# A change to a kernel

A Trainium2 kernel in raw Bass. Each change is traced through the code before it is run; then its result is given, and at the end why.

## The inputs

From the reference program:

~~~python
kernel_name = 'mk_seq_preln_d2_jaxref_r8_393f93'
~~~

The reference program's inputs, by name, type and shape:

~~~text
L0_attn_x: float32 [16, 512, 128]
L0_attn_w_dw: float32 [128, 3]
L0_attn_w_pw: float32 [128, 128]
L0_attn_w_qkv: float32 [384, 128]
L0_attn_w_o: float32 [128, 128]
L0_attn_w_gate: float32 [128, 128]
L0_attn_b_gate: float32 [128]
L0_attn_ln_g: float32 [128]
L0_attn_ln_b: float32 [128]
L0_attn_w_moe_gate: float32 [4, 128]
L0_attn_w1: float32 [4, 512, 128]
L0_attn_b1: float32 [4, 512]
L0_attn_w2: float32 [4, 128, 512]
L0_attn_b2: float32 [4, 128]
L0_ffn_gate_w: float32 [8, 128]
L0_ffn_expert_w1: float32 [8, 128, 256]
L0_ffn_expert_w2: float32 [8, 256, 128]
L0_ffn_ln_gamma: float32 [128]
L0_ffn_ln_beta: float32 [128]
L1_attn_Wq: float32 [128, 128]
L1_attn_Wk: float32 [128, 128]
L1_attn_Wv: float32 [128, 128]
L1_ffn_wr: float32 [128, 8]
L1_ffn_br: float32 [8]
L1_ffn_w1: float32 [8, 128, 512]
L1_ffn_b1: float32 [8, 512]
L1_ffn_w2: float32 [8, 512, 128]
L1_ffn_b2: float32 [8, 128]
~~~

## The kernel

This version passes the check below. Parts that the changes do not touch are left out, as marked.

~~~python
from contextlib import ExitStack
import numpy as np
import concourse.bass as bass
from concourse import mybir
F32 = mybir.dt.float32
F32R = mybir.dt.float32r
BF16 = mybir.dt.bfloat16
I32 = mybir.dt.int32
U32 = mybir.dt.uint32
ALU = mybir.AluOpType
ACT = mybir.ActivationFunctionType
AX = mybir.AxisListType
P = 128
BATCHES = 16
SEQ = 512
CT = SEQ // P
TOKENS = BATCHES * SEQ
TILES = TOKENS // P
HEADS, HD = 16, 8
MOE = 4
MOE_CHUNKS = 512 // P
EXPERTS = 8
LN_EPS = 1e-5
ROW = 260
COL_X, COL_TV, COL_ID = 128, 256, 257
SLOT = 256
# ... lines 27 to 41 left out
        at += n
    return at
NW = _columns()
# ... lines 45 to 51 stand in the diff
        at += n
    return at
NCONST = _const_columns()
def program(nc, x, wsmall, consts, w1t, w2t, wr0, wr1, br2, out):
    rows_dram = [nc.dram_tensor(f"rows{i}", (ROWS, ROW), F32, kind="Internal").ap() for i in range(2)]
    mid_dram = nc.dram_tensor("mid", (TOKENS, P), F32, kind="Internal").ap()
    with ExitStack() as ctx:
        def sb(name, shape, dt=F32):
            return ctx.enter_context(nc.sbuf_tensor(name, shape, dt))
# ... lines 61 to 63 left out
        before = sb("before", [P, P], BF16)
# ... lines 65 to 70 left out
        PS = ctx.enter_context(nc.psum_tensor("PS", [P, 8, 512], F32))
        def w(name):
            a, b = WCOLS[name]
            return W[:, a:b]
        def c(name):
            a, b = CCOLS[name]
            return C[:, a:b]
# ... lines 78 to 82 left out
        with ExitStack() as front, ExitStack() as sems:
            H = front.enter_context(nc.sbuf_tensor("H", [P, TOKENS], F32))
# ... lines 85 to 87 left out
            mixture(sems=sems, H=H, LG=LG, w1t=w1t, w2t=w2t, rows=rows_dram[0], scattered=scattered[0], **slots, **shared)
        clear_semaphores(nc)
        with ExitStack() as sems:
            routed(0, sems=sems, rows=rows_dram[0], weights=wr0, b2=None, dest=mid_dram, stored=stored[0], **slots, **shared)
# ... lines 92 to 98 left out
def after_previous(eng, sem, b, per=1):
    if not (isinstance(b, int) and b == 0):
        eng.wait_ge(sem, b * per)
# ... lines 102 to 104 left out
def setup(nc, sems, wsmall, consts, W, C, X, w, c, PS, before, ones, minus_half, eps, scratch):
    with ExitStack() as ctx:
        sem = lambda n: sems.enter_context(nc.semaphore(n))
        weights_in, consts_in, made = sem("weights_in"), sem("consts_in"), sem("made")
        block = ctx.enter_context(nc.Block())
        @block.sync
        def _(sp):
            sp.dma_start(W[:, :], wsmall).then_inc(weights_in, 16)
            sp.dma_start(C[:, :], consts).then_inc(consts_in, 16)
            sp.wait_ge(weights_in, 16)
            sp.wait_ge(consts_in, 16)
        @block.vector
        def _(dve):
# ... lines 118 to 122 left out
            nc.vector.tensor_copy(before[:, :], c("before"))
            dve.wait_ge(weights_in, 16)
            nc.vector.tensor_scalar(w("b_gate"), w("b_gate"), 0.5, None, ALU.mult)
            nc.vector.tensor_scalar(w("o"), w("o"), 0.5, None, ALU.mult).then_inc(made, 1)
def attention_front(nc, sems, X, w, c, PS, before, ones, minus_half, eps, scratch, H, LG, x):
    with ExitStack() as ctx:
        def sb(name, shape, dt=F32):
            return ctx.enter_context(nc.sbuf_tensor(name, shape, dt))
        def sem(name):
            return sems.enter_context(nc.semaphore("a_" + name))
# ... lines 133 to 137 left out
        carrier = sb("carrier", [P, CT])
        x1c = sb("x1c", [P, SEQ])
        xnT = sb("xnT", [P, SEQ + 2])
# ... lines 141 to 157 stand in the diff
        rdT = spread
        attn = sb("attn", [P, SEQ])
        th = sb("th", [P, SEQ])
# ... lines 161 to 167 left out
        minus_one = sb("minus_one", [P, 1])
        x_in = sem("x_in"); zeroed = sem("zeroed"); act_const = sem("act_const")
        ln1 = sem("ln1"); ln1_stats = sem("ln1_stats"); ve1_done = sem("ve1_done"); rstd1_ready = sem("rstd1_ready")
        xn_ready = sem("xn_ready"); xnT_psum = sem("xnT_psum"); xnT_ready = sem("xnT_ready")
        conv = sem("conv"); pw_psum = sem("pw_psum"); x1_ready = sem("x1_ready")
# ... lines 173 to 179 stand in the diff
        state_psum = sem("state_psum"); state_ready = sem("state_ready")
        den_psum = sem("den_psum"); den_step = sem("den_step"); spread_ready = sem("spread_ready"); rdT_psum = sem("rdT_psum"); rdT_ready = sem("rdT_ready")
        num_psum = sem("num_psum"); attn_ready = sem("attn_ready"); gate_psum = sem("gate_psum")
        wo_psum = sem("wo_psum"); th_ready = sem("th_ready"); x2_step = sem("x2_step")
        x2_psum = sem("x2_psum"); ln2 = sem("ln2"); ln2_stats = sem("ln2_stats"); ve2_done = sem("ve2_done")
        rstd2_ready = sem("rstd2_ready"); z_ready = sem("z_ready"); zT_psum = sem("zT_psum"); h_ready = sem("h_ready")
# ... lines 186 to 200 stand in the diff
            with eng.Fori(0, (BATCHES - 4) // 2) as i:
                for u in range(2):
                    b = i * 2 + (2 + u)
                    steps(b, u, b + 2, b + 1, b + (-1))
            steps(BATCHES - 2, 0, None, BATCHES - 1, BATCHES - 3)
            steps(BATCHES - 1, 1, None, None, BATCHES - 2)
            steps(None, 0, None, None, BATCHES - 1)
        @block.sync
        def _(sp):
            def load(b):
# ... lines 211 to 219 stand in the diff
        def _(pool):
            nc.gpsimd.memset(minus_one[:, :], -1.0).then_inc(act_const, 1)
# ... lines 222 to 224 left out
            nc.gpsimd.memset(vm[:, :, :, :, :], 0.0).then_inc(zeroed, 1)
            def inverse_deviation(b, stats_ready, mean_var, sums, done, result, ready):
                pool.wait_ge(stats_ready, b + 1)
# ... lines 228 to 244 stand in the diff
                    pool.wait_ge(x1_ready, f + 1)
                    if c_ is not None:
                        pool.wait_ge(gate_psum, c_ + 1)
                    nc.gpsimd.tensor_tensor(delta[:, 1 - u, 1:], x1T[:, 1 - u, 1:], x1T[:, 1 - u, 0:SEQ - 1],
                                            ALU.subtract).then_inc(delta_ready, 1)
            stages(pool, steps)
        @block.tensor
        def _(pe):
            def turn_xn(b):
                pe.wait_ge(xn_ready, b + 1)
                after_previous(pe, v_ready, b)
                for t in range(CT):
                    mm = nc.tensor.transpose(PS[:, 0, t * P:(t + 1) * P], xn[:, t, :], ident)
                mm.then_inc(xnT_psum, 1)
            def pointwise(b):
                pe.wait_ge(conv, 3 * b + 3)
# ... lines 261 to 274 stand in the diff
                    mm = nc.tensor.matmul(PS[:, 0, t * P:(t + 1) * P], x1T[:, u, t * P:(t + 1) * P],
                                          w("v"), start=True, stop=True)
                mm.then_inc(v_psum, 1)
            def turn_k(b, u):
                pe.wait_ge(phi_ready, 2 * b + 2)
# ... lines 280 to 298 stand in the diff
                    pe.wait_ge(den_step, 2 * b + 1)
                else:
# ... lines 301 to 321 stand in the diff
                for t in range(CT):
                    mm = nc.tensor.matmul(PS[:, 6, P + t * HEADS:P + (t + 1) * HEADS], prod[:, t * P:(t + 1) * P],
                                          c("heads"), start=False, stop=True, skip_group_check=True)
                mm.then_inc(den_psum, 1)
            def turn_spread(b):
                pe.wait_ge(spread_ready, b + 1)
                after_previous(pe, lg_ready, b)
                for t in range(CT):
                    mm = nc.tensor.transpose(PS[:, 7, t * P:(t + 1) * P], spread[:, t * P:(t + 1) * P], ident)
                mm.then_inc(rdT_psum, 1)
            def gate(b, u):
                pe.wait_ge(rdT_ready, b + 1)
                pe.wait_ge(delta_ready, b + 1)
                nc.tensor.matmul(PS[:, 7, :], w("gate"), delta[:, u, :], start=True, stop=True).then_inc(gate_psum, 1)
            def project_out(b):
                pe.wait_ge(attn_ready, b + 1)
                pe.wait_ge(th_ready, b + 1)
                nc.tensor.matmul(PS[:, 7, :], w("o"), attn[:, :], start=True, stop=True).then_inc(wo_psum, 1)
            def turn_x2(b):
                pe.wait_ge(x2_step, 2 * b + 2)
                for t in range(CT):
                    mm = nc.tensor.transpose(PS[:, 7, t * P:(t + 1) * P], x2T[:, t * P:(t + 1) * P], ident)
                mm.then_inc(x2_psum, 1)
            def turn_z(b):
                pe.wait_ge(z_ready, b + 1)
                for t in range(CT):
                    mm = nc.tensor.transpose(PS[:, 7, t * P:(t + 1) * P], z[:, t, :], ident)
                mm.then_inc(zT_psum, 1)
            def logits(b):
                pe.wait_ge(h_ready, b + 1)
                for t in range(CT):
# ... lines 353 to 402 stand in the diff
            nc.scalar.preload_act_table(ACT.Exp)
            act.wait_ge(act_const, 1)
            act.wait_ge(zeroed, 1)
            def copy_xnT(b):
                act.wait_ge(xnT_psum, b + 1)
                after_previous(act, x1_ready, b)
                nc.scalar.activation(xnT[:, 2:], PS[:, 0, :], ACT.Copy).then_inc(xnT_ready, 1)
                act.wait_ge(xnT_ready, b + 1)
# ... lines 411 to 417 stand in the diff
                    src = PS[:, 0, t * P:(t + 1) * P].rearrange("p (g j m) -> p j g m", j=4, m=HD)
                    ins = nc.scalar.activation(diagonal(vm, u, t), src, ACT.Copy)
# ... lines 420 to 433 stand in the diff
                                     ACT.Copy).then_inc(ktok_ready, 1)
            def spread_out(b):
                act.wait_ge(den_step, 2 * b + 2)
                nc.scalar.activation(spread[:, :].rearrange("p (h m) -> p h m", m=HD),
                                     den[:, 1, :].unsqueeze(2).to_broadcast([P, CT * HEADS, HD]),
                                     ACT.Copy).then_inc(spread_ready, 1)
            def copy_rdT(b):
                act.wait_ge(rdT_psum, b + 1)
                nc.scalar.activation(rdT[:, :], PS[:, 7, :], ACT.Copy).then_inc(rdT_ready, 1)
            def gate_tanh(b):
                act.wait_ge(gate_psum, b + 1)
                nc.scalar.activation(th[:, :], PS[:, 7, :], ACT.Tanh, bias=w("b_gate"), scale=0.5).then_inc(th_ready, 1)
            def scale_h(b):
                act.wait_ge(zT_psum, b + 1)
                nc.scalar.activation(H[:, bass.ds(b * SEQ, SEQ)], PS[:, 7, :], ACT.Identity, bias=w("ln_b"), scale=w("ln_g"))
                nc.scalar.activation(h[:, :], PS[:, 7, :], ACT.Identity, bias=w("ln_b"), scale=w("ln_g")).then_inc(h_ready, 1)
            def copy_logits(b):
# ... lines 451 to 474 stand in the diff
            stages(act, steps)
        @block.vector
        def _(dve):
            def stats(b):
# ... lines 479 to 483 left out
                for t in range(CT):
                    ins = nc.vector.bn_aggr(mv[:, t, :], st[:, t, :])
                ins.then_inc(ln1_stats, 1)
            def normalise(b):
                dve.wait_ge(rstd1_ready, b + 1)
                for t in range(CT):
                    xt = X[:, bass.ds(b * CT + t, 1), :].rearrange("p o d -> p (o d)")
                    ins = nc.vector.tensor_scalar(xn[:, t, :], xt, mv[:, t, 0:1], rstd[:, t:t + 1],
                                                  ALU.subtract, ALU.mult)
                ins.then_inc(xn_ready, 1)
            def convolve(b):
                for k in (1, 2):
                    dve.wait_ge(conv, 3 * b + k)
                    nc.vector.scalar_tensor_tensor(y[:, k % 2, :], xnT[:, k:k + SEQ], w("dw")[:, k:k + 1],
# ... lines 498 to 526 stand in the diff
                dve.wait_ge(state_psum, 3 * b + t + 1)
                nc.vector.tensor_tensor(state[:, t, :], PS[:, 6, 0:P], c("block"), ALU.mult).then_inc(state_ready, 1)
            def invert(b):
                dve.wait_ge(den_psum, b + 1)
# ... lines 531 to 543 stand in the diff
                nc.vector.tensor_tensor(attn[:, :], PS[:, 5, :], rdT[:, :], ALU.mult).then_inc(attn_ready, 1)
            def close(b):
                dve.wait_ge(wo_psum, b + 1)
                dve.wait_ge(th_ready, b + 1)
                nc.vector.scalar_tensor_tensor(x2T[:, :], th[:, :], 1.0, PS[:, 7, :], ALU.add, ALU.mult).then_inc(x2_step, 1)
                dve.wait_ge(x2_step, 2 * b + 1)
                dve.wait_ge(x1_copied, b + 1)
                nc.vector.tensor_tensor(x2T[:, :], x2T[:, :], x1c[:, :], ALU.add).then_inc(x2_step, 1)
            def stats2(b):
# ... lines 553 to 556 left out
                for t in range(CT):
                    ins = nc.vector.bn_aggr(mv2[:, t, :], st2[:, t, :])
                ins.then_inc(ln2_stats, 1)
            def residual2(b):
                nc.vector.tensor_tensor(tokens(X, b), tokens(X, b), PS[:, 7, :].rearrange("p (c d) -> p c d", c=CT),
                                        ALU.add)
            def normalise2(b):
                dve.wait_ge(rstd2_ready, b + 1)
                for t in range(CT):
# ... lines 566 to 614 stand in the diff
        def sb(name, shape, dt=F32):
            return ctx.enter_context(nc.sbuf_tensor("m_" + name, shape, dt))
        def sem(name):
            return sems.enter_context(nc.semaphore("m_" + name))
# ... lines 619 to 624 left out
        gate = sb("gate", [P, TILES, MOE])
# ... lines 626 to 637 left out
        parts = sem("parts")
# ... lines 639 to 644 left out
        block = ctx.enter_context(nc.Block())
        ident = c("ident")
        N = MOE * MOE_CHUNKS
        routing = Routing(0, ctx, nc, sems, X, w, c, PS, before, ones, minus_half, eps, scratch, rows, slot_row, slot_expert,
# ... lines 649 to 701 left out
        def _(pe):
# ... lines 703 to 730 left out
            def back(b, e):
# ... lines 732 to 734 left out
                for t in range(CT):
                    mm = nc.tensor.matmul(PS[:, 7, t * P:(t + 1) * P], oe[:, e % 2, t * P:(t + 1) * P], ident,
                                          is_transpose=True, start=(e == 0 and t == 0), stop=(e == MOE - 1),
                                          skip_group_check=True)
# ... lines 739 to 812 left out
        def _(dve):
# ... lines 814 to 836 left out
            def split_rows(b, v):
                rows = H[:, bass.ds(b * SEQ, SEQ)]
# ... lines 839 to 882 left out
class Routing:
    def __init__(self, layer, ctx, nc, sems, X, w, c, PS, before, ones, minus_half, eps, scratch, rows, slot_row, slot_expert,
                 bank, scattered, x_ready):
        self.layer, self.nc, self.X, self.c, self.before, self.ones = layer, nc, X, c, before, ones
        self.minus_half, self.eps, self.scratch, self.rows = minus_half, eps, scratch, rows
# ... lines 888 to 890 left out
        self.bias = w("br1")
        self.bank = PS[:, bank, :]
        def sb(name, shape, dt=F32):
            return ctx.enter_context(nc.sbuf_tensor(f"r{layer}_" + name, shape, dt))
        def sem(name):
            return sems.enter_context(nc.semaphore(f"r{layer}_" + name))
# ... lines 897 to 944 left out
        self.exp_ready = sem("exp_ready")
# ... lines 946 to 982 left out
        scores = self.bank[:, 0:CT * EXPERTS].rearrange("p (t e) -> p t e", t=CT)
# ... lines 984 to 1102 left out
            mm = nc.tensor.transpose(self.bank[:, t * P:(t + 1) * P], self.row[:, u, t, 0:P], self.c("ident"))
# ... lines 1104 to 1143 left out
def routed(layer, nc, sems, X, w, c, PS, before, ones, minus_half, eps, scratch, rows, weights, b2, dest, slot_row, slot_expert, stored):
    chunks = (2, 4)[layer]
    B1 = 2 * chunks * P
    with ExitStack() as ctx:
        def sb(name, shape, dt=F32):
            return ctx.enter_context(nc.sbuf_tensor(f"f{layer}_" + name, shape, dt))
        def sem(name):
            return sems.enter_context(nc.semaphore(f"f{layer}_" + name))
# ... lines 1152 to 1174 left out
        block = ctx.enter_context(nc.Block())
        ident = c("ident")
# ... lines 1177 to 1185 left out
        def since(s, n):
            return not isinstance(s, int) or s >= n
# ... lines 1188 to 1269 left out
        def _(act):
# ... lines 1271 to 1287 left out
            def gate(s, u, turn):
# ... lines 1289 to 1292 left out
                for a in range(2):
                    ins = nc.scalar.activation(y[:, v, a, :], PS[:, 6 + v, a * P:(a + 1) * P], ACT.Copy,
                                               scale=row[:, u, a, COL_TV:COL_TV + 1])
# ... lines 1296 to 1307 left out
        def _(dve):
# ... lines 1309 to 1317 left out
            def statistics(s, u):
# ... lines 1319 to 1327 left out
                for a in range(2):
                    ins = nc.vector.bn_aggr(mv[:, v, a, :], st[:, v, a, :])
                ins.then_inc(mv_ready, 1)
            def close(s, u):
                v = u % 2
                dve.wait_ge(mv_ready, s + 1)
                for a in range(2):
                    ins = nc.vector.scalar_tensor_tensor(centred[:, v, a, :], y[:, v, a, :], mv[:, v, a, 0:1], w("gamma"),
# ... lines 1336 to 1340 left out
                for a in range(2):
                    ins = nc.vector.scalar_tensor_tensor(res[:, u, a, :], centred[:, v, a, :], rstd[:, v, a:a + 1],
# ... lines 1343 to 1355 left out
def softmax_attention(nc, sems, X, w, c, PS, before, ones, minus_half, eps, scratch, mid, rows, slot_row, slot_expert, scattered):
    with ExitStack() as ctx:
        def sb(name, shape, dt=F32):
            return ctx.enter_context(nc.sbuf_tensor("s_" + name, shape, dt))
        def sem(name):
            return sems.enter_context(nc.semaphore("s_" + name))
# ... lines 1362 to 1382 left out
        block = ctx.enter_context(nc.Block())
        ident = c("ident")
# ... lines 1385 to 1399 left out
        def steps(eng, *which):
            return lambda b, u, turn: [lambda step=step: step(eng, b, u, turn) for step in which]
# ... lines 1402 to 1426 left out
        def _(pe):
            nc.tensor.matmul(PS[:, 1, 0:P], w("q1"), w("k1"), start=True, stop=True).then_inc(qk_psum, 1)
            def f(b, u):
# ... lines 1430 to 1435 left out
                def project():
# ... lines 1437 to 1445 left out
            def a(b, u, nxt, sent):
# ... lines 1447 to 1463 left out
                def weigh(t):
# ... lines 1465 to 1497 left out
        def _(act):
# ... lines 1499 to 1510 left out
            def a(b, u, nxt, sent):
                def exps(t):
# ... lines 1513 to 1536 left out
        def _(dve):
            dve.wait_ge(qk_psum, 1)
            nc.vector.tensor_copy(qk[:, :], PS[:, 1, 0:P]).then_inc(qk_ready, 1)
            def f(b, u):
                def stats():
# ... lines 1542 to 1545 left out
                    for t in range(CT):
                        ins = nc.vector.bn_aggr(mv[:, t, :], st[:, t, :])
                    ins.then_inc(ln_stats, 1)
                def normalise():
                    dve.wait_ge(rstd_ready, b + 1)
                    for t in range(CT):
                        xt = X[:, bass.ds(b * CT + t, 1), :].rearrange("p o d -> p (o d)")
                        ins = nc.vector.tensor_scalar(xn[:, t, :], xt, mv[:, t, 0:1], rstd[:, t:t + 1],
                                                      ALU.subtract, ALU.mult)
                    ins.then_inc(xn_ready, 1)
                return [stats, normalise]
            def a(b, u, nxt, sent):
# ... lines 1558 to 1572 left out
                def invert():
                    dve.wait_ge(prob_ready, CT * b + CT)
                    nc.vector.reciprocal(inverse[:, 0, :], total[:, :]).then_inc(inv_step, 1)
                    dve.wait_ge(inv_step, 2 * b + 1)
                    nc.vector.tensor_scalar(inverse[:, 1, :], inverse[:, 0, :], float(P) ** -0.5, None,
                                            ALU.mult).then_inc(inv_step, 1)
                def add_residual():
                    dve.wait_ge(inv_step, 2 * b + 2)
                    dve.wait_ge(out_psum, CT * b + CT)
                    for t in range(CT):
                        xt = X[:, bass.ds(b * CT + t, 1), :].rearrange("p o d -> p (o d)")
                        ins = nc.vector.scalar_tensor_tensor(xt, PS[:, 6, t * P:(t + 1) * P], inverse[:, 1, t:t + 1], xt,
                                                             ALU.mult, ALU.add)
                    ins.then_inc(x_ready, 1)
# ... lines 1587 to 1600 left out
                invert()
                add_residual()
# ... lines 1603 to 1621 stand in the diff
    t["sel"] = sel.reshape(P, -1)
    t["ids"] = p[:, None] + P * np.arange(TILES)[None, :]
    t["iota"] = np.broadcast_to(np.arange(EXPERTS), (P, EXPERTS))
    t["region"] = np.broadcast_to(REGION * np.arange(EXPERTS), (P, EXPERTS))
    t["slots"] = np.broadcast_to(np.arange(NSLOT), (P, NSLOT))
# ... lines 1627 to 1638 stand in the diff
        "router0": i["L0_ffn_gate_w"].T, "q1": i["L1_attn_Wq"], "k1": i["L1_attn_Wk"], "v1": i["L1_attn_Wv"].T,
        "router1": i["L1_ffn_wr"], "br1": rows(i["L1_ffn_br"]),
        "gamma": rows(i["L0_ffn_ln_gamma"]), "beta": rows(i["L0_ffn_ln_beta"]),
    }
    wsmall = np.concatenate([t[n] for n in WCOLS], axis=1)
# ... lines 1644 to 1664 left out
~~~

## The check

Each version is built for the chip and then run in the instruction-level simulator with its race detector on. The run must end, and the outputs must be finite and agree with the reference within bounds. A version can fail by a data race, a semaphore race, a deadlock, NaN or inf, wrong values, a read of memory that it has not written, or a refusal by the build. The simulator fills memory that was never written with NaN and refuses most reads of bytes that still belong to an earlier tile.

## Change 1, to the kernel above

~~~diff
--- before.py
+++ after.py
@@ -45,7 +45,7 @@
 CCOLS = {}
 def _const_columns():
     at = 0
-    for name, n in [("ident", P), ("cos", SEQ), ("sin", SEQ), ("tri", P), ("block", P), ("group", 4),
+    for name, n in [("ident", P), ("cos", SEQ), ("sin", SEQ), ("tri", P), ("block", P),
                     ("heads", HEADS), ("sel", MOE * P), ("before", P), ("ids", TILES), ("iota", EXPERTS),
                     ("region", EXPERTS), ("slots", NSLOT)]:
         CCOLS[name] = (at, at + n)
@@ -141,17 +141,19 @@
         y = sb("y", [P, 2, SEQ])
         x1T = sb("x1T", [P, 2, SEQ])
         delta = sb("delta", [P, 2, SEQ])
-        rot = sb("rot", [P, 2, SEQ])
-        ex = sb("ex", [P, SEQ])
+        rot = sb("rot", [P, 2, 2, SEQ])
+        ex = sb("ex", [P, 2, SEQ])
         qphi = sb("qphi", [P, 2, SEQ])
         kphi = sb("kphi", [P, 2, SEQ])
         vt = sb("vt", [P, 2, CT, P])
         vm = sb("vm", [P, 2, CT, 4, P])
         ktok = sb("ktok", [P, CT - 1, P])
-        qm = sb("qm", [P, 2, 4, SEQ])
+        parts = sb("parts", [P, 2, 2, SEQ], F32R)
+        kr = sb("kr", [P, 2, 4, SEQ], F32R)
+        qr = sb("qr", [P, 2, 4, SEQ], F32R)
         kp = sb("kp", [P, SEQ])
         prod = sb("prod", [P, SEQ])
-        am = sb("am", [P, 3, 4 * P])
+        am = sb("am", [P, 4, 4 * P])
         state = sb("state", [P, CT - 1, P])
         den = sb("den", [P, 2, CT * HEADS])
         spread = sb("spread", [P, SEQ])
@@ -173,7 +175,8 @@
         delta_ready = sem("delta_ready")
         qk_psum = sem("qk_psum"); qk_read = sem("qk_read"); rot_step = sem("rot_step"); exp_ready = sem("exp_ready")
         phi_ready = sem("phi_ready"); v_psum = sem("v_psum"); v_ready = sem("v_ready")
-        kT_psum = sem("kT_psum"); ktok_ready = sem("ktok_ready"); qm_ready = sem("qm_ready")
+        kT_psum = sem("kT_psum"); ktok_ready = sem("ktok_ready"); hi_ready = sem("hi_ready"); parts_ready = sem("parts_ready")
+        q_stacked = sem("q_stacked"); k_stacked = sem("k_stacked")
         x1_copied = sem("x1_copied"); carried = sem("carried")
         kp_ready = sem("kp_ready"); prod_ready = sem("prod_ready")
         scores_psum = sem("scores_psum"); am_ready = sem("am_ready"); am_used = sem("am_used")
@@ -186,15 +189,17 @@
         lg_psum = sem("lg_psum"); lg_ready = sem("lg_ready")
         block = ctx.enter_context(nc.Block())
         ident = c("ident")
-        SCORE_BANK = [3, 4] * 4 + [1, 2, 3, 4] * 2
+        COPIES = 16 * 3 * 4
         def diagonal(t, u, tile):
             base = t[:, u, tile, 0, 0:1]
             ap = [list(base.ap[0]), [P + HD, 4], [4 * HD, 4], [1, HD]]
             return bass.AP(tensor=base.tensor, offset=base.offset, ap=ap)
         def tokens(t, b):
             return t[:, bass.ds(b * CT, CT), :]
+        def since(b, n):
+            return not isinstance(b, int) or b >= n
         def stages(eng, steps):
-            steps(None, 0, 0, None, None)
+            steps(None, 1, 0, None, None)
             steps(None, 1, 1, 0, None)
             steps(0, 0, 2, 1, None)
             steps(1, 1, 3, 2, 0)
@@ -211,9 +216,19 @@
                 after_previous(sp, x_in, b, 16)
                 src = x[bass.ds(b, 1), :, :].rearrange("o (c p) d -> p (o c) d", p=P)
                 sp.dma_start(X[:, bass.ds(b * CT, CT), :], src).then_inc(x_in, 16)
+            def stack(b, u):
+                for which, (dst, order, signal) in enumerate([(qr, (0, 1, 0), q_stacked), (kr, (0, 0, 1), k_stacked)]):
+                    sp.wait_ge(parts_ready, 2 * b + which + 1)
+                    for slot, part in enumerate(order):
+                        for j in range(4):
+                            rows = slice(32 * j + HD * slot, 32 * j + HD * slot + HD)
+                            sp.dma_start(dst[rows, u, :, :].bitcast(F32),
+                                         parts[32 * j:32 * j + 32, which, part, :].bitcast(F32)).then_inc(signal, 16)
             def steps(b, u, n, f, c_):
                 if n is not None:
                     load(n)
+                if f is not None:
+                    stack(f, 1 - u)
             stages(sp, steps)
             sp.wait_ge(x_in, 16 * BATCHES)
         @block.gpsimd
@@ -228,17 +243,25 @@
                 nc.gpsimd.tensor_tensor(sums[:, :], mean_var[:, :, 1], eps[:, 0:CT], ALU.add).then_inc(done, 1)
                 pool.wait_ge(done, b + 1)
                 nc.gpsimd.tensor_tensor(result[:, :], sums[:, :], minus_half[:, :], ALU.pow).then_inc(ready, 1)
+            def low_part(b, u, which, full):
+                pool.wait_ge(hi_ready, 2 * b + which + 1)
+                nc.gpsimd.tensor_tensor(parts[:, which, 1, :], full[:, u, :], parts[:, which, 0, :].bitcast(F32),
+                                        ALU.subtract).then_inc(parts_ready, 1)
             def steps(b, u, n, f, c_):
-                if b is not None:
-                    pool.wait_ge(kp_ready, b + 1)
-                    nc.gpsimd.tensor_tensor(prod[:, :], qphi[:, u, :], kp[:, :], ALU.mult).then_inc(prod_ready, 1)
                 if n is not None:
                     inverse_deviation(n, ln1_stats, mv, ve, ve1_done, rstd, rstd1_ready)
+                if f is not None:
+                    low_part(f, 1 - u, 0, qphi)
+                    low_part(f, 1 - u, 1, kphi)
                 if b is not None:
                     after_previous(pool, x2_step, b, 2)
                     after_previous(pool, carried, b)
                     nc.gpsimd.tensor_tensor(carrier[:, :], minus_half[:, :], minus_half[:, :], ALU.mult).then_inc(carried, 1)
                     nc.gpsimd.tensor_copy(x1c[:, :], x1T[:, u, :]).then_inc(x1_copied, 1)
+                if f is not None:
+                    pool.wait_ge(kp_ready, f + 1)
+                    after_previous(pool, den_psum, f)
+                    nc.gpsimd.tensor_tensor(prod[:, :], qphi[:, 1 - u, :], kp[:, :], ALU.mult).then_inc(prod_ready, 1)
                 if c_ is not None:
                     inverse_deviation(c_, ln2_stats, mv2, ve2, ve2_done, rstd2, rstd2_ready)
                 if f is not None:
@@ -261,14 +284,11 @@
                 nc.tensor.matmul(PS[:, 0, :], w("pw"), y[:, 0, :], start=True, stop=True).then_inc(pw_psum, 1)
             def project(b, u, name, n):
                 pe.wait_ge(x1_ready, b + 1)
-                if n:
-                    pe.wait_ge(qk_read, 2 * b + 1)
-                else:
-                    after_previous(pe, qk_read, b, 2)
-                    if not isinstance(b, int) or b >= 2:
-                        pe.wait_ge(am_ready, 16 * (b + (-1)))
-                nc.tensor.matmul(PS[:, 1, :], w(name), x1T[:, u, :], start=True, stop=True)
-                nc.tensor.matmul(PS[:, 2, :], w(name + "s"), x1T[:, u, :],
+                after_previous(pe, qk_read, b, 2)
+                if since(b, 2):
+                    pe.wait_ge(am_ready, 16 * (b + (-1)) - 2 * (1 - n))
+                nc.tensor.matmul(PS[:, 1 + 2 * n, :], w(name), x1T[:, u, :], start=True, stop=True)
+                nc.tensor.matmul(PS[:, 2 + 2 * n, :], w(name + "s"), x1T[:, u, :],
                                  start=True, stop=True).then_inc(qk_psum, 1)
             def values(b, u):
                 for t in range(CT):
@@ -280,19 +300,23 @@
                 for t in range(CT - 1):
                     mm = nc.tensor.transpose(PS[:, 6, (t + 1) * P:(t + 2) * P], kphi[:, u, t * P:(t + 1) * P], ident)
                 mm.then_inc(kT_psum, 1)
-            def scores(b, u, n, f):
-                t, g = divmod(n, 4)
-                if n >= 2 and n not in (8, 9):
-                    pe.wait_ge(am_ready, 16 * b + n - (1 if n < 8 else 3))
-                elif n < 2:
-                    after_previous(pe, am_ready, b, 16)
-                elif f is not None:
-                    pe.wait_ge(qk_read, 2 * f + 2)
-                if n == 0:
-                    pe.wait_ge(qm_ready, b + 1)
-                rows, cols = slice(32 * g, 32 * g + 32), slice(t * P, (t + 1) * P)
-                nc.tensor.matmul(PS[:, SCORE_BANK[n], :].rearrange("p (j q) -> p j q", j=4), kphi[rows, u, cols],
-                                 qm[rows, u, :, cols], start=True, stop=True).then_inc(scores_psum, 1)
+            def scores(b, u, t, f):
+                if t:
+                    pe.wait_ge(am_ready, 16 * b + 4 * t)
+                else:
+                    if f is not None:
+                        pe.wait_ge(qk_read, 2 * f + 2)
+                    else:
+                        after_previous(pe, am_ready, b, 16)
+                    pe.wait_ge(q_stacked, COPIES * (b + 1))
+                    pe.wait_ge(k_stacked, COPIES * (b + 1))
+                for g in range(4):
+                    for j in range(4):
+                        rows, cols = slice(32 * j, 32 * j + 3 * HD), slice(t * P, (t + 1) * P)
+                        mm = nc.tensor.matmul(PS[:, 1 + j, g * P:(g + 1) * P], kr[rows, u, g, cols], qr[rows, u, g, cols],
+                                              start=True, stop=True)
+                        if g == 3:
+                            mm.then_inc(scores_psum, 1)
             def update_state(b, u, t):
                 if t:
                     pe.wait_ge(state_ready, 3 * b + t)
@@ -301,21 +325,21 @@
                     pe.wait_ge(ktok_ready, b + 1)
                 nc.tensor.matmul(PS[:, 6, 0:P], ktok[:, t, :], vt[:, u, t, :], start=(t == 0), stop=True,
                                  skip_group_check=True).then_inc(state_psum, 1)
-            def weigh(b, u, n):
-                t, g = divmod(n, 4)
-                if n == 0:
+            def weigh(b, u, t):
+                if t == 0:
                     after_previous(pe, attn_ready, b)
-                if g == 0 and t:
+                else:
                     pe.wait_ge(state_ready, 3 * b + t)
                     nc.tensor.matmul(PS[:, 5, t * P:(t + 1) * P], state[:, t - 1, :],
                                      qphi[:, u, t * P:(t + 1) * P], start=True, stop=False, skip_group_check=True)
-                pe.wait_ge(am_ready, 16 * b + n + 1)
                 for j in range(4):
-                    mm = nc.tensor.matmul(PS[32 * g:32 * g + 32, 5, t * P:(t + 1) * P],
-                                          vm[:, u, t, j, 32 * g:32 * g + 32],
-                                          am[:, n % 3, j * P:(j + 1) * P],
-                                          start=(t == 0 and j == 0), stop=(j == 3), skip_group_check=True)
-                mm.then_inc(am_used, 1)
+                    pe.wait_ge(am_ready, 16 * b + 4 * t + j + 1)
+                    for g in range(4):
+                        mm = nc.tensor.matmul(PS[32 * g:32 * g + 32, 5, t * P:(t + 1) * P],
+                                              vm[:, u, t, j, 32 * g:32 * g + 32],
+                                              am[:, j, g * P:(g + 1) * P],
+                                              start=(t == 0 and j == 0), stop=(j == 3), skip_group_check=True)
+                    mm.then_inc(am_used, 1)
             def denominators(b):
                 pe.wait_ge(prod_ready, b + 1)
                 pe.wait_ge(state_ready, 3 * b + 1)
@@ -353,50 +377,47 @@
                     mm = nc.tensor.matmul(PS[:, 7, t * MOE:(t + 1) * MOE], h[:, t * P:(t + 1) * P], w("moe_gate"),
                                           start=True, stop=True)
                 mm.then_inc(lg_psum, 1)
-            def steps(b, u, n_, f, c_):
+            def steps(b, u, n, f, c_):
+                if f is not None:
+                    project(f, 1 - u, "q", 0)
+                if c_ is not None:
+                    weigh(c_, 1 - u, 3)
+                if f is not None:
+                    project(f, 1 - u, "k", 1)
                 if b is not None:
                     turn_k(b, u)
-                    pe.wait_ge(v_ready, b + 1)
-                for n in range(16):
-                    if b is not None:
-                        if n < 8:
-                            scores(b, u, n, f)
-                        if 7 <= n < 15:
-                            scores(b, u, n + 1, f)
-                    if c_ is not None:
-                        if n == 0:
-                            gate(c_, 1 - u)
-                        if n == 2:
-                            project_out(c_)
-                        if n == 5:
-                            turn_x2(c_)
-                        if n == 9:
-                            turn_z(c_)
-                        if n == 11:
-                            logits(c_)
-                    if f is not None:
-                        if n == 0:
-                            project(f, 1 - u, "q", 0)
-                        if n == 1:
-                            values(f, 1 - u)
-                        if n == 4:
-                            project(f, 1 - u, "k", 1)
-                    if n_ is not None:
-                        if n == 9:
-                            turn_xn(n_)
-                        if n == 13:
-                            pointwise(n_)
-                    if b is not None:
-                        if n in (1, 5, 9):
-                            update_state(b, u, n // 4)
-                        if n >= 1:
-                            weigh(b, u, n - 1)
-                        if n == 3:
-                            denominators(b)
-                        if n == 12:
-                            turn_spread(b)
+                if c_ is not None:
+                    gate(c_, 1 - u)
                 if b is not None:
-                    weigh(b, u, 15)
+                    scores(b, u, 0, f)
+                if c_ is not None:
+                    project_out(c_)
+                if f is not None:
+                    values(f, 1 - u)
+                if b is not None:
+                    update_state(b, u, 0)
+                    weigh(b, u, 0)
+                    scores(b, u, 1, f)
+                    denominators(b)
+                if c_ is not None:
+                    turn_x2(c_)
+                if n is not None:
+                    turn_xn(n)
+                if b is not None:
+                    update_state(b, u, 1)
+                    weigh(b, u, 1)
+                    scores(b, u, 2, f)
+                if n is not None:
+                    pointwise(n)
+                if b is not None:
+                    update_state(b, u, 2)
+                    weigh(b, u, 2)
+                    scores(b, u, 3, f)
+                if c_ is not None:
+                    turn_z(c_)
+                    logits(c_)
+                if b is not None:
+                    turn_spread(b)
             stages(pe, steps)
         @block.scalar
         def _(act):
@@ -411,7 +432,7 @@
                 nc.scalar.activation(y[:, 0, :], xnT[:, 0:SEQ], ACT.Copy, scale=w("dw")[:, 0:1]).then_inc(conv, 1)
             def copy_v(b, u):
                 act.wait_ge(v_psum, b + 1)
-                if not isinstance(b, int) or b >= 2:
+                if since(b, 2):
                     act.wait_ge(am_used, 16 * (b + (-1)))
                 nc.scalar.activation(vt[:, u, :, :].rearrange("p c d -> p (c d)"), PS[:, 0, :], ACT.Copy)
                 for t in range(CT):
@@ -420,14 +441,13 @@
                 ins.then_inc(v_ready, 1)
             def exps(b, n):
                 act.wait_ge(rot_step, 6 * b + 3 * n + 3)
-                nc.scalar.activation(ex[:, :], rot[:, 0, :], ACT.Exp, bias=minus_one[:, 0:1]).then_inc(exp_ready, 1)
-            def mask_queries(b, u):
-                act.wait_ge(phi_ready, 2 * b + 1)
-                if not isinstance(b, int) or b >= 2:
+                nc.scalar.activation(ex[:, n, :], rot[:, n, 0, :], ACT.Exp, bias=minus_one[:, 0:1]).then_inc(exp_ready, 1)
+            def high_part(b, u, which, full):
+                act.wait_ge(phi_ready, 2 * b + which + 1)
+                after_previous(act, (q_stacked, k_stacked)[which], b, COPIES)
+                if since(b, 2):
                     act.wait_ge(scores_psum, 16 * (b + (-1)))
-                for j in range(4):
-                    ins = nc.scalar.activation(qm[:, u, j, :], qphi[:, u, :], ACT.Copy, scale=c("group")[:, j:j + 1])
-                ins.then_inc(qm_ready, 1)
+                nc.scalar.activation(parts[:, which, 0, :], full[:, u, :], ACT.Copy).then_inc(hi_ready, 1)
             def copy_k(b):
                 act.wait_ge(kT_psum, b + 1)
                 nc.scalar.activation(ktok[:, :, :].rearrange("p c d -> p (c d)"), PS[:, 6, P:CT * P],
@@ -451,24 +471,23 @@
                 act.wait_ge(lg_psum, b + 1)
                 nc.scalar.activation(LG[:, bass.ds(b * (CT * MOE), CT * MOE)], PS[:, 7, 0:CT * MOE],
                                      ACT.Copy).then_inc(lg_ready, 1)
-            def steps(b, u, n_, f, c_):
+            def steps(b, u, n, f, c_):
                 if b is not None:
                     copy_k(b)
                 if c_ is not None:
                     gate_tanh(c_)
                 if f is not None:
+                    exps(f, 0)
+                    exps(f, 1)
+                    high_part(f, 1 - u, 0, qphi)
                     copy_v(f, 1 - u)
-                    exps(f, 0)
+                    high_part(f, 1 - u, 1, kphi)
                 if b is not None:
                     spread_out(b)
-                if f is not None:
-                    exps(f, 1)
-                    mask_queries(f, 1 - u)
+                if n is not None:
+                    copy_xnT(n)
                 if c_ is not None:
                     scale_h(c_)
-                if n_ is not None:
-                    copy_xnT(n_)
-                if c_ is not None:
                     copy_logits(c_)
                 if b is not None:
                     copy_rdT(b)
@@ -498,29 +517,27 @@
                                                    y[:, 1 - k % 2, :], ALU.mult, ALU.add).then_inc(conv, 1)
             def residual(b, u):
                 dve.wait_ge(pw_psum, b + 1)
-                if not isinstance(b, int) or b >= 2:
+                if since(b, 2):
                     dve.wait_ge(x1_copied, b + (-1))
                     dve.wait_ge(delta_ready, b + (-1))
                 nc.vector.tensor_tensor(x1T[:, u, :], PS[:, 0, :], xnT[:, 2:], ALU.add).then_inc(x1_ready, 1)
             def rotate(b, n):
-                if n:
-                    dve.wait_ge(phi_ready, 2 * b + 1)
-                else:
-                    after_previous(dve, phi_ready, b, 2)
+                after_previous(dve, phi_ready, b, 2)
                 dve.wait_ge(qk_psum, 2 * b + n + 1)
-                nc.vector.tensor_tensor(rot[:, 0, :], PS[:, 1, :], c("cos"), ALU.mult).then_inc(rot_step, 1)
-                nc.vector.tensor_tensor(rot[:, 1, :], PS[:, 2, :], c("sin"), ALU.mult).then_inc(qk_read, 1)
+                nc.vector.tensor_tensor(rot[:, n, 0, :], PS[:, 1 + 2 * n, :], c("cos"), ALU.mult).then_inc(rot_step, 1)
+                nc.vector.tensor_tensor(rot[:, n, 1, :], PS[:, 2 + 2 * n, :], c("sin"), ALU.mult).then_inc(qk_read, 1)
             def rotated(b, n):
                 dve.wait_ge(rot_step, 6 * b + 3 * n + 1)
                 dve.wait_ge(qk_read, 2 * b + n + 1)
-                nc.vector.scalar_tensor_tensor(rot[:, 0, :], rot[:, 0, :], 1.0, rot[:, 1, :],
+                nc.vector.scalar_tensor_tensor(rot[:, n, 0, :], rot[:, n, 0, :], 1.0, rot[:, n, 1, :],
                                                ALU.add, ALU.add).then_inc(rot_step, 2)
             def phi(b, u, n, dst):
                 dve.wait_ge(exp_ready, 2 * b + n + 1)
-                nc.vector.scalar_tensor_tensor(dst[:, u, :], ex[:, :], 1.0, rot[:, 0, :], ALU.min,
+                nc.vector.scalar_tensor_tensor(dst[:, u, :], ex[:, n, :], 1.0, rot[:, n, 0, :], ALU.min,
                                                ALU.max).then_inc(phi_ready, 1)
             def prefix(b, u):
                 dve.wait_ge(phi_ready, 2 * b + 2)
+                after_previous(dve, prod_ready, b)
                 nc.vector.tensor_tensor_scan(kp[:, :], kphi[:, u, :], kphi[:, u, :], 0.0,
                                              ALU.add, ALU.max).then_inc(kp_ready, 1)
             def mask_state(b, t):
@@ -531,13 +548,16 @@
                 nc.vector.tensor_scalar(den[:, 0, :], PS[:, 6, P:P + CT * HEADS], 1e-6, None, ALU.add).then_inc(den_step, 1)
                 dve.wait_ge(den_step, 2 * b + 1)
                 nc.vector.reciprocal(den[:, 1, :], den[:, 0, :]).then_inc(den_step, 1)
-            def mask_scores(b, n):
-                dve.wait_ge(scores_psum, 16 * b + n + 1)
-                if n >= 3:
-                    dve.wait_ge(am_used, 16 * b + n - 2)
-                nc.vector.tensor_tensor(am[:, n % 3, :].rearrange("p (j q) -> p j q", j=4),
-                                        PS[:, SCORE_BANK[n], :].rearrange("p (j q) -> p j q", j=4),
-                                        c("tri").unsqueeze(1).to_broadcast([P, 4, P]), ALU.mult).then_inc(am_ready, 1)
+            def mask_scores(b, t):
+                for j in range(4):
+                    dve.wait_ge(scores_psum, 16 * b + 4 * t + j + 1)
+                    if t:
+                        dve.wait_ge(am_used, 16 * b + 4 * (t - 1) + j + 1)
+                    else:
+                        after_previous(dve, am_used, b, 16)
+                    nc.vector.tensor_tensor(am[:, j, :].rearrange("p (g q) -> p g q", g=4),
+                                            PS[:, 1 + j, :].rearrange("p (g q) -> p g q", g=4),
+                                            c("tri").unsqueeze(1).to_broadcast([P, 4, P]), ALU.mult).then_inc(am_ready, 1)
             def divide(b):
                 dve.wait_ge(am_used, 16 * b + 16)
                 dve.wait_ge(rdT_ready, b + 1)
@@ -566,49 +586,48 @@
                     ins = nc.vector.tensor_scalar(z[:, t, :], PS[:, 7, t * P:(t + 1) * P], mv2[:, t, 0:1],
                                                   rstd2[:, t:t + 1], ALU.subtract, ALU.mult)
                 ins.then_inc(z_ready, 1)
-            def steps(b, u, n_, f, c_):
+            def steps(b, u, n, f, c_):
+                if n is not None:
+                    stats(n)
+                if f is not None:
+                    rotate(f, 0)
                 if c_ is not None:
                     divide(c_)
+                if f is not None:
+                    rotated(f, 0)
+                    rotate(f, 1)
+                    rotated(f, 1)
+                    phi(f, 1 - u, 0, qphi)
                 if b is not None:
-                    prefix(b, u)
-                for n in range(16):
-                    if b is not None:
-                        if n in (2, 6, 10):
-                            mask_state(b, n // 4)
-                        if n == 4:
-                            invert(b)
-                        mask_scores(b, n)
-                    if f is not None:
-                        if n == 1:
-                            rotate(f, 0)
-                        if n == 2:
-                            rotated(f, 0)
-                        if n == 4:
-                            phi(f, 1 - u, 0, qphi)
-                        if n == 6:
-                            rotate(f, 1)
-                        if n == 6:
-                            rotated(f, 1)
-                        if n == 6:
-                            phi(f, 1 - u, 1, kphi)
-                    if c_ is not None:
-                        if n == 3:
-                            close(c_)
-                        if n == 4:
-                            stats2(c_)
-                        if n == 7:
-                            residual2(c_)
-                        if n == 8:
-                            normalise2(c_)
-                    if n_ is not None:
-                        if n == 0:
-                            stats(n_)
-                        if n == 9:
-                            normalise(n_)
-                        if n == 11:
-                            convolve(n_)
-                        if n == 14:
-                            residual(n_, u)
+                    mask_scores(b, 0)
+                    mask_state(b, 0)
+                if f is not None:
+                    phi(f, 1 - u, 1, kphi)
+                    prefix(f, 1 - u)
+                if c_ is not None:
+                    close(c_)
+                if n is not None:
+                    normalise(n)
+                if b is not None:
+                    invert(b)
+                    mask_scores(b, 1)
+                    mask_state(b, 1)
+                if c_ is not None:
+                    stats2(c_)
+                if n is not None:
+                    convolve(n)
+                if c_ is not None:
+                    residual2(c_)
+                if b is not None:
+                    mask_scores(b, 2)
+                if c_ is not None:
+                    normalise2(c_)
+                if b is not None:
+                    mask_state(b, 2)
+                if n is not None:
+                    residual(n, u)
+                if b is not None:
+                    mask_scores(b, 3)
             stages(dve, steps)
 def mixture(nc, sems, X, w, c, PS, before, ones, minus_half, eps, scratch, H, LG, w1t, w2t, rows, slot_row, slot_expert, scattered):
     with ExitStack() as ctx:
@@ -1603,19 +1622,22 @@
             routing.dve_begin(dve)
             stages(dve, f, a, steps(dve, routing.dve_statistics, routing.dve_normalise, routing.dve_pick, routing.dve_place))
             routing.dve_end(dve)
+def _stacked_rows():
+    p = np.arange(P)
+    return 32 * (p % 4) + HD * (p // 32) + p % 32 // 4
 def _constants():
     t = {}
     p = np.arange(P)
+    nat = _stacked_rows()
     t["ident"] = np.eye(P)
     inv_freq = (np.float32(1.0) / np.power(np.float32(10000.0), np.arange(0, HD, 2, dtype=np.float32) / np.float32(HD))).astype(np.float32)
-    theta = np.arange(SEQ, dtype=np.float32)[None, :] * inv_freq[(p % HD) // 2][:, None]
+    theta = np.arange(SEQ, dtype=np.float32)[None, :] * inv_freq[(nat % HD) // 2][:, None]
     t["cos"] = np.cos(theta)
-    t["sin"] = np.sin(theta) * np.where(p % 2 == 0, -1.0, 1.0)[:, None]
+    t["sin"] = np.sin(theta) * np.where(nat % 2 == 0, -1.0, 1.0)[:, None]
     t["tri"] = p[:, None] <= p[None, :]
     t["before"] = p[:, None] < p[None, :]
-    t["block"] = p[:, None] // HD == p[None, :] // HD
-    t["group"] = (p[:, None] % 32) // HD == np.arange(4)[None, :]
-    t["heads"] = p[:, None] // HD == np.arange(HEADS)[None, :]
+    t["block"] = nat[:, None] // HD == p[None, :] // HD
+    t["heads"] = nat[:, None] // HD == np.arange(HEADS)[None, :]
     sel = np.zeros((P, MOE, P))
     for e in range(MOE):
         sel[[e, e + MOE], e, :] = 1.0
@@ -1627,12 +1649,12 @@
     return np.concatenate([np.asarray(t[n], np.float32) for n in CCOLS], axis=1)
 def _layout(i):
     qkv = i["L0_attn_w_qkv"]
-    swap = np.arange(P) ^ 1
+    nat = _stacked_rows()
     col = lambda a: a.reshape(-1, 1)
     rows = lambda a: np.broadcast_to(a, (P, a.shape[-1]))
     t = {
-        "pw": i["L0_attn_w_pw"].T, "q": qkv[:P].T, "qs": qkv[:P][swap].T, "k": qkv[P:2 * P].T,
-        "ks": qkv[P:2 * P][swap].T, "v": qkv[2 * P:].T, "o": i["L0_attn_w_o"].T, "gate": i["L0_attn_w_gate"].T,
+        "pw": i["L0_attn_w_pw"].T, "q": qkv[:P][nat].T, "qs": qkv[:P][nat ^ 1].T, "k": qkv[P:2 * P][nat].T,
+        "ks": qkv[P:2 * P][nat ^ 1].T, "v": qkv[2 * P:].T, "o": i["L0_attn_w_o"].T, "gate": i["L0_attn_w_gate"].T,
         "moe_gate": i["L0_attn_w_moe_gate"].T, "dw": i["L0_attn_w_dw"], "b_gate": col(i["L0_attn_b_gate"]),
         "ln_g": col(i["L0_attn_ln_g"]), "ln_b": col(i["L0_attn_ln_b"]),
         "b1": i["L0_attn_b1"].reshape(MOE * MOE_CHUNKS, P).T, "b2": i["L0_attn_b2"].T,
~~~

### Trace

1. The diff in order.
- `CCOLS` loses "group".
- SBUF: `rot` and `ex` get a slot for q and one for k. `qm` goes. `parts`, `kr`, `qr` (F32R) arrive, and `am` has four slots.
- Semaphores: `qm_ready` is replaced by `hi_ready`, `parts_ready`, `q_stacked`, `k_stacked`.
- `SCORE_BANK` goes; `COPIES = 192` and `since` come in.
- `stages`: the first prologue call changes from `steps(None, 0, 0, None, None)` to `steps(None, 1, 0, None, None)`.
- SP gains `stack`; Pool gains `low_part`, and `prod` moves to stage f.
- PE: projections use banks 1 to 4, scores use K=24 rows into banks 1 to 4, `weigh` goes by tile, and the order is rewritten.
- ACT: `high_part` replaces `mask_queries`.
- DVE: `rotate`, `phi`, `prefix`, `mask_scores` and the order are rewritten.
- Host: rows of q and k are permuted by `_stacked_rows`, with cos, sin, block and heads to match.

2. Is "group" still read? Its only printed reader was `mask_queries`, which is removed. `qm` and `SCORE_BANK` also lose their printed users. Closed.

3. Space. Growth per partition is rot 4096, ex 2048, parts 8192, kr 16384, qr 16384, am 2048, less qm 16384, which is 32768 bytes. The printed large tensors (X 32 KiB, H 32 KiB, vm 16 KiB, qr and kr 32 KiB, the 2 to 8 KiB ones, W and C about 16 KiB) bring the sum to the neighbourhood of the 208 KiB that the Trainium skill's SBUF page gives as usable. Several allocations are in left-out lines (x2T, z, scratch and others), so the exact total cannot be formed. This stays an open risk with no printed line that shows an overflow.

4. Stack counts. For q, three slots times four j times 16 is 192 per batch, and `COPIES = 16 * 3 * 4` is 192. Scores(0) waits `q_stacked >= 192` and `k_stacked >= 192`, both full totals. A source of 32 partitions by 512 and a destination `[8, 4, 512]` have the same 16384 elements. Source partition 32j+r goes to row r//4, group r%4. With `nat = 32*(p%4) + 8*(p//32) + (p%32)//4`, that is head group g = p%4, j = p//32, m = (p%32)//4. The destination row m, group g agrees. Orders (0,1,0) and (0,0,1) give hi·hi + lo·hi + hi·lo. Closed.

5. Reuse of stack buffers. `high_part(b)` waits `(q_stacked, k_stacked)[which] >= 192*b`, so the previous batch's DMAs have read `parts`. It waits `scores_psum >= 16*(b-1)` from b=2, so scores(b-2) are done before `qr`/`kr` of that slot are rewritten. `low_part` follows through `hi_ready`. Closed.

6. Operands. `rows = slice(32*j, 32*j + 24)` starts at 0, 32, 64, 96, the row-tile starts. Each j writes its own bank 1+j, so different row tiles do not share a bank. `parts` is written by ACT and Pool as F32R, and DMAs bitcast both sides to F32, so no cast is requested on SP. Closed on the printed lines.

7. Banks 1 to 4 between projection and scores. `project(f, "q", 0)` waits `am_ready >= 16*(f-1) - 2`, meaning the masks of j=0 and j=1 at t=3 of batch f-2 are complete; banks 1 and 2 are free. The k projection waits `16*(f-1)`; banks 3 and 4 are free. `scores(b, u, 0, f)` waits `qk_read >= 2*f + 2`; `qk_read` is on the second read, after the `rot_step` read on the same DVE queue, and both reads of each pair precede it in FIFO order. The am slot j waits `am_used` of its previous use. Closed.

8. Slot parity. Does every batch write and read the same half of `x1T`?
- The writer is `residual(n, u)`: `nc.vector.tensor_tensor(x1T[:, u, :], PS[:, 0, :], xnT[:, 2:], ALU.add)`.
- The readers are `project(f, 1 - u, ...)`, `values(f, 1 - u)`, and Pool's delta, which reads `x1T[:, 1 - u, 1:]`. Stage b later reads `x1T[:, u, :]` for `x1c`.

9. Trips by hand.
- Call 1, `steps(None, 1, 0, None, None)`: n=0, u=1, so `residual(0, 1)` writes `x1T[:, 1, :]` and raises `x1_ready` to 1.
- Call 2, `steps(None, 1, 1, 0, None)`: f=0, u=1, so `project(0, 0, "q", 0)` waits `x1_ready >= 1` and reads `x1T[:, 0, :]`. In the same call `residual(1, 1)` writes half 1 again.
- Call 3, `steps(0, 0, 2, 1, None)`: `residual(2, 0)` is the first write to half 0; f=1 reads half 1, which is right.
- Middle, loop i=0, u=0: b=2, n=4 writes half 0, f=3 reads half 1. Right.
- Last, `steps(BATCHES - 2, 0, None, BATCHES - 1, ...)`: f=15 reads half 1, written as n=15 with u=1. Right.
Only batch 0 is misplaced. With the old u=0 in call 1 it would have landed in half 0.

10. Could another line put data into `x1T[:, 0, :]` before call 2? The printed writers of `x1T` are `residual` alone. Left-out Pool lines stand among the initialising memsets and are not guessed at; even a clear there would give batch 0 zeros, hence wrong values. H, X and the setup tensors are separate allocations live alongside.

11. Is the read reached? PE in call 1 runs `turn_xn(0)` and `pointwise(0)`, fed by DVE stats, normalise and convolve and by ACT `copy_xnT(0)`. In call 2 the q projection is PE's first instruction: `after_previous` skips for b=0, `since(0, 2)` is false, `x1_ready` is 1. Pool may reach its delta read of the same half later, after its `low_part` waits. So nothing blocks PE from reading the unwritten half.

12. Weighing. The stacking counts, PSUM handovers and am slots close. The space total is uncertain. The certain fault on every schedule is call 1 with u=1: batch 0 is stored in half 1 while its first consumer reads half 0, never written. The forecast is a read of unwritten memory at `project(0, 0, "q", 0)`, with NaN downstream as the lesser description and a space refusal as the remaining alternative.

Verdict before the run: it reads memory that it has not written, or goes out of bounds (chance of passing: 3 in 100).

### Result

The version read memory that it had not written, or went out of bounds.

~~~text
RuntimeError: Attempt to read data for sbuf tensor x1T (id: 27) accessed memory that's uninitialized
~~~

## Trying a fix

Step 9 already found this fault: the uninitialised `x1T` (id 27) in the message is half 0, which `project(0, 0, "q", 0)` reads while `residual(0, 1)` stored batch 0 in half 1. The first prologue call in `stages` must pass slot 0 again.

~~~diff
--- before.py
+++ after.py
@@ -200,5 +200,5 @@
             return not isinstance(b, int) or b >= n
         def stages(eng, steps):
-            steps(None, 1, 0, None, None)
+            steps(None, 0, 0, None, None)
             steps(None, 1, 1, 0, None)
             steps(0, 0, 2, 1, None)
~~~

With slot 0 in the first call, `residual(0, 0)` fills the half that batch 0's projections, values, delta and `x1c` read, and batch 1 keeps half 1. No count or allocation changes, and the run got past the build, so the space question is settled. What remains is a second fault in stacking, the F32R parts or bank reuse that the early stop hid; `divide` before `phi` and the full stack counts make that unlikely. Chance of passing: 92 in 100.

The patched version passed the check.

The run confirms that with batch 0 back in half 0 the check passes, space included; the patched version was not run on a chip. The message names `x1T` but neither a half nor a reader, so the try's "is half 0" is read from the code, not from the message. The patch cures the fault: it takes back that one argument and gives up no overlap and nothing else of the change.

## Why change 1 failed

The deciding rule comes from the code: a semaphore count says that batch 0 is ready, not which half holds it. Before the change the first prologue call passed u=0, so u alternated from the start. A chip would be harmed too (not run): by the code, batch 0's projections, values, delta and residual copy never read batch 0's x1, which `residual(1, 1)` overwrites.

The trace in hindsight. Steps 8 to 11 decided it, with the hand run of the first two calls in step 9, and they hold. The growth in step 3 recounts to 32768 bytes for the tensors it lists, `COPIES` to 192, and the last trip's n=15 to u=1.

Step 3 rested on left-out allocations and an estimate for W and C. The failing version ran far enough to read `x1T`, so the build accepted the space, and the patched version passed with the same tensors. Step 10 left open a clear of `x1T` in unseen lines; the message shows that bytes read there were not written. The closures of steps 4 to 7 agree with the patched version's simulator pass, which proves nothing about a chip.

To carry over. When a change alters the buffer slot that a pipeline call passes, follow each batch that the call handles from the half its producer writes to the half its consumers read; a satisfied ready count does not show that both use the same half.
